# A change to a kernel

A Trainium2 kernel in raw Bass for eight cores. Each change is traced through the code before it is run; then its result is given, and at the end why.

## The inputs

From the reference program:

~~~python
kernel_name = 'mk_prb_d1_jaxref_2048_d8fb3e'
~~~

The reference program's inputs, by name, type and shape, before any split over the cores:

~~~text
L0_attn_q: float32 [4, 4096, 2048]
L0_attn_W_q: float32 [2048, 2048]
L0_attn_W_k: float32 [2048, 2048]
L0_attn_W_v: float32 [2048, 2048]
L0_attn_W_o: float32 [2048, 2048]
L0_ffn_w1: float32 [8192, 2048]
L0_ffn_b1: float32 [8192]
L0_ffn_ln_g: float32 [8192]
L0_ffn_ln_b: float32 [8192]
L0_ffn_w2: float32 [2048, 8192]
L0_ffn_b2: float32 [2048]
~~~

## The kernel

This version passes the check below. Parts that the changes do not touch are left out, as marked.

~~~python
import math
from contextlib import ExitStack
import numpy as np
import concourse.bass as bass
import concourse.mybir as mybir
from concourse.bass_utils import run_bass_kernel_spmd
F32 = mybir.dt.float32
BF16 = mybir.dt.bfloat16
FP8 = mybir.dt.float8e4
U8 = mybir.dt.uint8
AF = mybir.ActivationFunctionType
ALU = mybir.AluOpType
AX = mybir.AxisListType
MAGIC = 12582912.0
NEGBIG = -1.0e9
EPS = 1e-5
D = 2048
KV = 4096
OWN = 2048
INNER = 8192
DC = 16
NT = 32
NO = 16
SCALE = 1.0 / math.sqrt(D)
PE, DVE, ACT, POOL, SP = "pe", "dve", "act", "pool", "sp"
ENGS = (PE, DVE, ACT, POOL, SP)
class Prog:
    def __init__(self):
        self.nc = bass.Bass("TRN2", target_bir_lowering=False)
        self.q = {e: [] for e in ENGS}
        self.sems = {}
        self.cnt = {}
        self.passed = {e: {} for e in ENGS}
        self.phase = "0"
        self.dma_open = {}
        self.nbar = 0
    def sem(self, name):
        if name not in self.sems:
            self.sems[name] = self.nc.alloc_semaphore(name=name)
            self.cnt[name] = 0
        return self.sems[name]
    def bump(self, name, k):
        self.sem(name)
        self.cnt[name] += k
        return (name, self.cnt[name])
    def wait(self, eng, *toks):
        need = {}
        for t in toks:
            if t is not None and t[1] > need.get(t[0], 0):
                need[t[0]] = t[1]
        for name, v in need.items():
            if self.passed[eng].get(name, 0) < v:
                self.passed[eng][name] = v
                s = self.sem(name)
                self.q[eng].append(lambda e, s=s, v=v: e.wait_ge(s, v))
    def put(self, eng, fn, waits, sig=True):
        self.wait(eng, *waits)
        if not sig:
            self.q[eng].append(fn)
            return None
        tok = self.bump(f"{eng}_{self.phase}", 1)
        s = self.sems[tok[0]]
        self.q[eng].append(lambda e: fn(e).then_inc(s, 1))
        return tok
    def flush(self):
        todo = self.q
        self.q = {e: [] for e in ENGS}
        def run(items):
            def body(eng):
                for fn in items:
                    fn(eng)
            return body
# ... lines 73 to 77 left out
    def barrier(self, keep=()):
        for name, v in list(self.dma_open.items()):
            if name not in keep:
                self.wait(SP, (name, v))
                del self.dma_open[name]
        self.nbar += 1
        s, v = self.sem("bar"), 5 * self.nbar
        def stop(e):
            e.drain()
            e.nop().then_inc(s, 1)
            e.wait_ge(s, v)
        for eng in ENGS:
            self.q[eng].append(stop)
        self.flush()
    def dma(self, eng, slot, out, in_, *waits):
        self.wait(eng, *waits)
        tok = self.bump(slot, 16)
        self.dma_open[slot] = tok[1]
        s = self.sems[slot]
        self.q[eng].append(lambda e: e.dma_start(out=out, in_=in_).then_inc(s, 16))
        return tok
    def mm(self, out, lhsT, rhs, start, stop, *waits, sig=False):
        return self.put(PE, lambda e: e.matmul(out, lhsT, rhs, start=start, stop=stop), waits, sig)
    def tr(self, out, in_, ident, *waits, sig=False):
        return self.put(PE, lambda e: e.transpose(out, in_, ident), waits, sig)
    def act(self, out, in_, func, *waits, scale=1.0, bias=0.0, acc=None):
        return self.put(ACT, lambda e: e.activation(out, in_, func, bias=bias, scale=scale,
                                                    accum_out=acc), waits)
    def sgn8(self, out, in_, bias, *waits):
        return self.put(ACT, lambda e: e.activation(out, in_, AF.Sign, bias=bias, saturate=False),
                        waits)
    def acp(self, out, in_, *waits):
        return self.put(ACT, lambda e: e.copy(out, in_), waits)
    def vcp(self, out, in_, *waits):
        return self.put(DVE, lambda e: e.tensor_copy(out, in_), waits)
    def ts(self, out, in_, s1, s2, o1, o2, *waits):
        return self.put(DVE, lambda e: e.tensor_scalar(out, in_, s1, s2, o1, o2), waits)
    def ts1(self, out, in_, s1, o1, *waits):
        return self.put(DVE, lambda e: e.tensor_scalar(out, in_, s1, None, o1), waits)
    def tt(self, out, a, b, op, *waits):
        return self.put(DVE, lambda e: e.tensor_tensor(out, a, b, op), waits)
    def stt(self, out, a, s, b, o1, o2, *waits):
        return self.put(DVE, lambda e: e.scalar_tensor_tensor(out, a, s, b, o1, o2), waits)
    def red(self, out, in_, op, *waits, absv=False, neg=False):
        return self.put(DVE, lambda e: e.tensor_reduce(out, in_, axis=AX.X, op=op, negate=neg,
                                                       apply_absolute_value=absv), waits)
    def gtt(self, out, a, b, op, *waits):
        return self.put(POOL, lambda e: e.tensor_tensor(out, a, b, op), waits)
    def rcp(self, out, in_, *waits):
        return self.put(DVE, lambda e: e.reciprocal(out, in_), waits)
KB = 1024
R1, R2, R3, R4, BG, END = 0, 64 * KB, 136 * KB, 168 * KB, 186 * KB, 204 * KB
class Build(Prog):
    def declare(self):
        nc = self.nc
        def din(name, shape):
            return nc.dram_tensor(name, shape, F32, kind="ExternalInput").ap()
        def scr(name, shape, dt):
            return nc.dram_tensor(name, shape, dt, kind="Internal").ap()
# ... lines 137 to 146 left out
        self.b2_in = din("b2_in", [128, D])
# ... lines 148 to 150 left out
        self.y = nc.dram_tensor("y", [OWN, D], F32, kind="ExternalOutput").ap()
# ... lines 152 to 155 left out
        self.wq_scr = [scr("w1q_scr", [32, 128, 4096], FP8), scr("w2q_scr", [32, 128, 4096], FP8)]
        self.base_scr = scr("base_scr", [NO, 128, D], F32)
    def at(self, name, cols, dt, off):
        return self.nc.alloc_sbuf_tensor_at(name, [128, cols], dt, offset=self.org + off).ap()
    def banks(self, st, names, dts=None):
        out = []
        for n in names:
            dt = BF16 if n.startswith("T") else F32
            out.append(st.enter_context(self.nc.psum_tensor(n, [128, 1024 if dt == BF16 else 512],
                                                            dt)).ap())
        return out
    def init(self, st):
        nc = self.nc
        self.org = (nc.sbuf_base + 31) // 32 * 32
        off = [0]
        def const(name, cols, dt):
            size = cols * (2 if dt == BF16 else 4)
            t = self.at(name, cols, dt, off[0])
            off[0] += (size + 31) // 32 * 32
            return t
        self.ident = const("ident", 128, BF16)
        self.mask = const("mask", 256, F32)
        self.onesf = const("onesf", 128, F32)
# ... lines 179 to 185 left out
        self.RS = const("RS", 32, F32)
        self.NB = const("NB", 32, F32)
        self.QS = const("QS", 16, F32)
        self.BST = [const(f"BST{i}", 24, F32) for i in range(2)]
        self.DQ = const("DQ", 16, F32)
        self.D2 = const("D2", 16, F32)
        self.HS = [const(f"HS{i}", 32, F32) for i in range(2)]
        assert off[0] <= 3904
        self.org += 3904
        assert self.org + END <= nc.sbuf_usable_end
        self.WS = [self.at(f"WS{i}", 1024, F32, BG + 4 * KB * i) for i in range(4)]
        self.WS += [self.at(f"WS{4 + i}", 1024, F32, R4 + o * KB) for i, o in enumerate((8, 12, 4, 8))]
        self.O8 = [self.at(f"O8_{i}", 2048, FP8, o) for i, o in enumerate((BG + 16 * KB, R4 + 2 * KB))]
        identf = self.at("identf", 128, F32, R4)
        a = self.dma(SP, "i0", identf, self.ident_in)
        b = self.dma(SP, "i1", self.mask, self.mask_in)
        self.phase = "k"
        self.put(DVE, lambda e: e.memset(self.eps, EPS), ())
        self.put(DVE, lambda e: e.memset(self.nmag, -MAGIC), ())
        self.put(DVE, lambda e: e.memset(self.onesf, 1.0), ())
        self.c_tok = self.vcp(self.ident, identf, a, b)
        for eng in (ACT, PE, SP):
            self.wait(eng, self.c_tok)
    def tick(self, rate):
        self.due += rate
        while self.due >= 1.0:
            self.due -= 1.0
            if self.bg_n < self.bg_max:
                next(self.bg, None)
    def mean(self, wi):
        m = self.wm[wi]
        t = self.red(m[:, 3:4], self.absacc, ALU.add, self.stat_tok)
        t = self.mm(self.mean_ps[:, 0:1], self.onesf, m[:, 3:4], True, True, t, *self.mean_w, sig=True)
        t = self.ts(m[:, 0:1], self.mean_ps[:, 0:1], 1.0 / (D * INNER), 1e-5, ALU.mult, ALU.max, t)
        self.mean_rd = t
        self.mean_tok = self.rcp(m[:, 1:2], m[:, 0:1], t)
    def background(self):
        units = [(k, wi, u) for wi in range(2) for k in "sq" for u in range(128)]
        src = (self.w1_in, self.w2_in)
        ld, d, sto, in_buf = {}, {}, {}, {}
        self.loaded = 0
        ENG = {ACT: "a", POOL: "p", SP: "s"}
        self.wq_tok = [[[] for _ in range(32)] for _ in range(2)]
        self.bg_end = []
        def refill():
            while self.spare and self.loaded < len(units):
                n = self.loaded
                self.loaded += 1
                b, toks = self.spare.pop(0)
                _, wi, u = units[n]
                in_buf[n] = b
                ld[n] = self.dma(self.bg_eng, f"wl{ENG[self.bg_eng]}{b}", self.WS[b],
                                 src[wi][u // 2][:, (u % 2) * 1024:(u % 2 + 1) * 1024], *toks)
        def release(n, t):
            b = in_buf[n]
            if b in self.retire:
                self.retire.remove(b)
                self.retired[b] = t
            else:
                self.spare.append((b, (t,)))
            refill()
        def sign(n):
            _, wi, u = units[n]
            b = u // 2 % 2
            t = self.sgn8(self.O8[b][:, u % 2 * 1024:(u % 2 + 1) * 1024], self.WS[in_buf[n]], self.nmag,
                          d[n], sto.get(b), *self.o8_w)
            self.o8_w = ()
            release(n, t)
            if u % 2:
                sto[b] = self.dma(self.bg_eng, f"wst{ENG[self.bg_eng]}{b}",
                                  self.wq_scr[wi][u // 4][:, b * 2048:(b + 1) * 2048].bitcast(U8),
                                  self.O8[b].bitcast(U8), t)
                self.wq_tok[wi][u // 4].append(sto[b])
            self.bg_end = [t, *sto.values()]
        refill()
        yield
        for n, (kind, wi, u) in enumerate(units):
            if kind == "s":
                if u == 0 and n:
                    sign(n - 1)
                w = self.WS[in_buf[n]]
                t = self.act(w, w, AF.Abs, ld[n], acc=self.absacc[:, u:u + 1])
                release(n, t)
                self.stat_tok = t
            else:
                if u == 0:
                    self.mean(wi)
                w = self.WS[in_buf[n]]
                d[n] = self.ts(w, w, self.wm[wi][:, 1:2], MAGIC, ALU.mult, ALU.add, ld[n],
                               self.mean_tok)
                if u:
                    sign(n - 1)
            self.bg_n = n + 1
            yield
        sign(len(units) - 1)
    def phase_kq(self):
        st = ExitStack()
        W = [self.at(f"WKQ{j}", 4096, BF16, R2 + 8 * KB * j) for j in range(8)]
        T1 = [self.at("RT1a", 1024, F32, R2 + 64 * KB), self.at("RT1b", 1024, F32, R1 + 56 * KB)]
        T2 = [self.at("RT2a", 1024, F32, R2 + 68 * KB), self.at("RT2b", 1024, F32, R1 + 60 * KB)]
        XT = [self.at(f"XT{i}", 8192, BF16, R3 + 16 * KB * i) for i in range(2)]
        XA = [self.at(f"XA{i}", D, F32, R1 + 8 * KB * i) for i in range(4)]
        XN = [self.at(f"XN{i}", D, BF16, R1 + (32 + 4 * i) * KB) for i in range(3)]
        XQ = self.at("XQ", D, BF16, R1 + 44 * KB)
        XQT = [self.at(f"XQT{i}", D, BF16, R1 + (48 + 4 * i) * KB) for i in range(2)]
        TR = [self.at(f"TR{i}", 1024, F32, R4 + 4 * KB * i) for i in range(3)]
        KO = [self.at(f"KO{i}", 1024, BF16, R4 + (12 + 2 * i) * KB) for i in range(3)]
        self.QT = [self.at(f"QT{g}", 8192, BF16, R1 + 16 * KB * g) for g in range(4)]
        KP = [st.enter_context(self.nc.psum_tensor(f"KP{i}", [128, 1024], F32)).ap()
              for i in range(3)]
        TP = self.banks(st, ["TP0", "TP1"])
        MV, SD, RS, NB, QS = self.MV, self.SD, self.RS, self.NB, self.QS
# ... lines 298 to 302 left out
        pair_t, rope_mul, rope_t, ko_st, tr_ld, w_ld, xo_ld = {}, {}, {}, {}, {}, {}, {}
        own = lambda t: t % 2 == 0
        def load(t):
            if t < NT:
                xa_ld[t] = self.dma(SP, f"xa{t % 4}", XA[t % 4], self.x_in[t], xa_free.get(t - 4))
        def step_a(t):
            x = XA[t % 4]
            bst = self.BST[t % 2]
            for c in range(4):
                s = self.put(DVE, lambda e, c=c: e.bn_stats(bst[:, 6 * c:6 * c + 6],
                                                            x[:, 512 * c:512 * c + 512]),
                             (xa_ld[t],) if c == 0 else ())
            aggr[t] = self.put(DVE, lambda e: e.bn_aggr(MV[:, 2 * t:2 * t + 2], bst), (s,))
            rs_t[t] = self.act(SD[:, t:t + 1], MV[:, 2 * t + 1:2 * t + 2], AF.Sqrt, aggr[t],
                               bias=self.eps)
# ... lines 318 to 333 left out
        def step_c(t):
            i = t // 2
            x, q = XA[t % 4], QS[:, 8 * (i % 2):8 * (i % 2) + 8]
            a = self.red(q[:, 2:3], x, ALU.max, t32[t], absv=True)
            r = self.rcp(q[:, 3:4], SD[:, t:t + 1], r2_t[t])
            m = self.ts(self.amax[:, i:i + 1], q[:, 2:3], q[:, 3:4], 1e-5, ALU.mult, ALU.max, a, r)
            v = self.rcp(q[:, 4:5], self.amax[:, i:i + 1], m)
            s = self.ts(q[:, 5:6], q[:, 4:5], q[:, 3:4], 127.0, ALU.mult, ALU.mult, v)
            z = self.ts(x, x, q[:, 5:6], MAGIC, ALU.mult, ALU.add, s, xn_t[t])
            xq_t[t] = self.act(XQ, x, AF.Identity, z, xq_pe[0], bias=self.nmag)
            xa_free[t] = xq_t[t]
            load(t + 4)
        def transposes(src, dst, ready, *w):
            for h in range(2):
                for d in range(8):
                    pe = self.tr(TP[h][:, d * 128:(d + 1) * 128],
                                 src[:, (h * 8 + d) * 128:(h * 8 + d + 1) * 128], self.ident,
                                 ready, tp_free[h], sig=(d == 7))
                tp_free[h] = self.acp(dst[:, h * 1024:(h + 1) * 1024], TP[h], pe, *w)
            return pe, tp_free[1]
        def step_p(t):
            b = t // 4
            dst = XT[b % 2][:, (t % 4) * 2048:(t % 4 + 1) * 2048]
            xn_pe[t], xt_t[t] = transposes(XN[t % 3], dst, xn_t[t], pair_t.get(8 * (b - 2) + 7),
                                           xo_st.get(t - 8))
            if own(t):
                xo_st[t] = self.dma(SP, f"xos{t // 2 % 4}", self.xo_scr[t // 2], dst, xt_t[t])
        def step_q(t):
            i = t // 2
            xq_pe[0], ev = transposes(XQ, XQT[i % 2], xq_t[t], xqt_st.get(i - 2))
            xqt_st[i] = self.dma(SP, f"xqs{i % 2}", self.xq_scr[i], XQT[i % 2], ev)
        def trig(s):
            if s < 96:
                tr_ld[s] = self.dma(SP, f"tr{s % 3}", TR[s % 3], self.tr_in[s], rope_mul.get(s - 3))
        def xo_load(g):
            b = 8 + g
            for z in range(4):
                i = 4 * g + z
                t = 2 * i
                xo_ld[b, z] = self.dma(SP, f"xol{b % 2}{z}", XT[b % 2][:, z * 2048:(z + 1) * 2048],
                                       self.xo_scr[i], xo_st[t], pair_t[8 * (b - 2) + 7],
                                       *(xo_st[4 * (b - 2) + y] for y in (0, 2) if b < 10))
# ... lines 376 to 388 left out
        def rope(s):
# ... lines 390 to 407 left out
            else:
                qo = self.QT[b - 8][:, j * 1024:(j + 1) * 1024]
                gone = ()
                if s == 64:
                    gone = (rope_t[63], xn_pe[31], xq_pe[0], xn_t[31], xq_t[30], xn_st[29], xn_st[30],
                            xn_st[31], xqt_st[14], xqt_st[15])
                self.tt(qo[:, 0:512], t1[:, 0:512], t2[:, 512:1024], ALU.subtract, a, m, *gone)
                rope_t[s] = self.tt(qo[:, 512:1024], t2[:, 0:512], t1[:, 512:1024], ALU.add)
            trig(s + 3)
        for t in range(4):
            load(t)
        for j in range(8):
            w_ld[j, False] = self.dma(POOL, f"wkq{j}", W[j], self.wk_in[j],
                                      xa_ld[3] if j > 1 else None)
        for s in range(3):
            trig(s)
        plan = {}
        for t in range(NT):
            s0 = 2 * t - 11
            plan.setdefault(s0, []).append((step_a, t))
            plan.setdefault(s0 + 1, []).append((step_b, t))
            plan.setdefault(s0 + 2, []).append((step_p, t))
            if own(t):
                plan.setdefault(s0 + 2, []).append((step_c, t))
                plan.setdefault(s0 + 3, []).append((step_q, t))
        for s in range(min(plan), 96):
            if s >= 0:
                pair(s)
            for fn, t in plan.get(s, ()):
                fn(t)
            if s >= 0:
                if s >= 55 and s % 8 == 7 and s // 8 < 10:
                    xo_load(s // 8 - 6)
                rope(s)
            if s == 3:
                next(self.bg)
            elif s > 3:
                self.tick(1.1 if s < 64 else 2.0)
        while self.bg_n < 128:
            next(self.bg)
        self.pair_t, self.rope_t, self.ko_st, self.xn_st, self.xqt_st = pair_t, rope_t, ko_st, xn_st, xqt_st
        e = [rope_mul[93], rope_mul[94], rope_mul[95]]
        self.bank = [e[0], e[0], e[1], e[1], e[2], e[2], tp_free[0], tp_free[1]]
        self.o8_w = (e[0],)
        for b in (4, 5):
            self.spare.append((b, (e[2], ko_st[61], ko_st[62], ko_st[63])))
        st.close()
    def pieces(self):
        order = [("x", 0, q) for q in range(8)]
        order += [("x", e, q) for e in (1, 2, 3) for q in (6, 7, 5, 4, 3, 2, 1, 0)]
        order += [("v", v, 0) for v in range(16)]
        order += [("o", e, q) for e in range(4) for q in range(4)]
        self.order = order[::-1]
        self.U = [self.at(f"U{i}", 2048, BF16, R3 + 4 * KB * i) for i in range(8)]
        self.u_at, self.u_ld = {}, {}
        self.left = {}
    def fetch(self, slot, *waits):
        if not self.order:
            return
        kind, e, q = self.order[-1]
        if kind == "o" and slot > 5:
            self.left[slot] = waits
            return
        p = self.order.pop()
        dst = self.U[slot]
        if kind != "x":
            src = self.wv_in[e] if kind == "v" else self.wo_in[4 * e + q]
            tok = self.dma(POOL, f"uw{slot}", dst, src, *waits)
        else:
            src = self.xn_scr[4 * q:4 * q + 4, :, e * 512:(e + 1) * 512].rearrange("k p c -> p k c")
            dst = dst.rearrange("p (k c) -> p k c", k=4)
            tok = self.dma(SP, f"u{slot}", dst, src, *waits, *(self.xn_st[4 * q + z] for z in range(4)))
        self.u_at[p], self.u_ld[p] = slot, tok
    def phase_att(self):
        self.phase = "a"
        st = ExitStack()
        B = self.banks(st, [f"AT{i}" for i in range(8)])
        bank = self.bank
        QT = self.QT
        KBL = [self.at(f"KB{i}", 8192, BF16, R3 + 16 * KB * i) for i in range(2)]
        po = [0, 6 * KB, 20 * KB, 42 * KB]
        P = [self.at(f"P{g}", (8 * g + 6) * 512, BF16, R2 + po[g]) for g in range(4)]
        NBM, LB, CC = [self.at(n, 128, F32, R4 + 4 * KB + 512 * k)
                       for k, n in enumerate(("NBM", "LB", "CC"))]
        SS = self.at("SS", 64, F32, R4 + 4 * KB + 1536)
        DT = [self.at(f"DT{i}", 128, BF16, R4 + 6 * KB + 256 * i) for i in range(4)]
        self.AXT = self.at("AXT", 16 * 2048, BF16, R1)
        AXT = self.AXT
        s_bank, p_bank = (6, 7, 0, 1), (2, 3)
        kb_ld, kb_pe, exp_t, rc_t, dt_pe, pt_ev = {}, {}, {}, {}, {}, {}
        nS, ndt, nev = [0], [0], [0]
        todo, due = [], []
        self.mean_ps, self.mean_w, self.bg_max, self.bg_eng = B[2], [bank[2]], 512, POOL
        def kload(n):
            deps = [self.ko_st[8 * n + j] for j in range(8)]
            free = (self.pair_t[87], self.pair_t[95])[n] if n < 2 else kb_pe[n - 2]
            kb_ld[n] = self.dma(SP, f"kb{n % 2}", KBL[n % 2], self.kt_scr[n], free, *deps)
        def pdst(i, kb, n):
            g, il = i // 4, i % 4
            if kb <= 2 * g:
                v = P[g][:, kb * 2048:(kb + 1) * 2048].rearrange("p (k c) -> p k c", c=512)
                return v[:, 0:n, il * 128:(il + 1) * 128]
            b = (8 * g + 4) * 512
            v = P[g][:, b:b + 1024].rearrange("p (k c) -> p k c", c=256)
            return v[:, 0:n, (il - 2) * 128:(il - 1) * 128]
        def unit(kb, i):
            g, il = i // 4, i % 4
            w = min(512, 128 * (2 * i + 2) - 512 * kb)
            z = s_bank[nS[0] % 4]
            nS[0] += 1
            S = B[z]
            for d in range(DC):
                c = (d // 2) * 1024 + (d % 2) * 512
                t = self.mm(S[:, 0:w], QT[g][:, c + il * 128:c + il * 128 + 128],
                            KBL[kb % 2][:, c:c + w], d == 0, d == DC - 1,
                            self.rope_t[71 + 8 * g], kb_ld[kb], bank[z], sig=(d == DC - 1))
            kb_pe[kb] = t
            col = i * 8 + kb
            if kb == i // 2:
                off = 256 * i - 512 * kb
                t = self.tt(S[:, off:off + 256], S[:, off:off + 256], self.mask, ALU.add, t)
            t = self.red(NBM[:, col:col + 1], S[:, 0:w], ALU.max, t, neg=True)
            bank[z] = exp_t[i] = self.act(pdst(i, kb, w // 128),
                                          S[:, 0:w].rearrange("p (k c) -> p k c", c=128), AF.Exp, t,
                                          bias=NBM[:, col:col + 1], acc=LB[:, col:col + 1])
        def final(i):
            k, c0, ss = i // 2 + 1, i * 8, SS[:, 4 * i:4 * i + 4]
            a = self.red(ss[:, 0:1], NBM[:, c0:c0 + k], ALU.min, exp_t[i])
            b = self.act(CC[:, c0:c0 + k], NBM[:, c0:c0 + k], AF.Exp, a, scale=-1.0, bias=ss[:, 0:1])
            c = self.tt(LB[:, c0:c0 + k], LB[:, c0:c0 + k], CC[:, c0:c0 + k], ALU.mult, b)
            c = self.red(ss[:, 1:2], LB[:, c0:c0 + k], ALU.add, c)
            c = self.rcp(ss[:, 2:3], ss[:, 1:2], c)
            rc_t[i] = self.ts1(CC[:, c0:c0 + k], CC[:, c0:c0 + k], ss[:, 2:3], ALU.mult, c)
        def ptrans(i):
            for kb in range(i // 2 + 1):
                n = min(4, 2 * i + 2 - 4 * kb)
                m = ndt[0]
                ndt[0] += 1
                dt, z, col = DT[m % 4], p_bank[m % 2], i * 8 + kb
                t = self.ts1(dt, self.ident, CC[:, col:col + 1], ALU.mult, rc_t[i], dt_pe.get(m - 4))
                v = pdst(i, kb, n)
                for k in range(n):
                    dt_pe[m] = self.mm(B[z][:, k * 128:(k + 1) * 128], v[:, k, :], dt, True, True, t,
                                       exp_t[i], bank[z], sig=(k == n - 1))
                src = B[z][:, 0:n * 128].rearrange("p (k c) -> p k c", c=128)
                bank[z] = (self.acp if m % 2 else self.vcp)(v, src, dt_pe[m])
                pt_ev[i, m % 2] = bank[z]
                yield
        def sprinkle(n):
            while n and todo:
                if next(todo[0], todo) is todo:
                    todo.pop(0)
                else:
                    n -= 1
        kload(0)
        kload(1)
        for kb in range(8):
            for i in range(2 * kb, 16):
                unit(kb, i)
                if i < 2 * kb + 2:
                    final(i)
                    due.append((nS[0] + 2, ptrans(i)))
                while due and due[0][0] <= nS[0]:
                    todo.append(due.pop(0)[1])
                sprinkle(1 if kb < 3 else 2 if kb < 6 else 4)
                self.tick(1.45)
                if kb == 0 and i == 0:
                    bank[2] = self.mean_rd
            if kb < 6:
                kload(kb + 2)
        for z in range(8):
            self.fetch(z, kb_pe[6 + z // 4])
        def attx(e, g, idx):
            set_ = ((4, 5, 6, 7), (0, 1, 2, 3))[idx % 2]
            ready = [t for i in range(4 * g, 4 * g + 4) for t in (pt_ev.get((i, 0)), pt_ev.get((i, 1)))]
            kbs = [2 * g, 2 * g + 1] + list(range(2 * g - 1, -1, -1))
            for y, kb in enumerate(kbs):
                p = ("x", e, kb)
                U = self.U[self.u_at[p]]
                for k in range(4):
                    kc = 4 * kb + k
                    off = 128 * max(0, (kc - 8 * g) // 2)
                    if kb <= 2 * g:
                        mov = P[g][:, kc * 512 + off:(kc + 1) * 512]
                    else:
                        c = (8 * g + 4) * 512 + k * 256
                        mov = P[g][:, c + off - 256:c + 256]
                    for d in range(4):
                        stop = y == len(kbs) - 1 and k == 3
                        t = self.mm(B[set_[d]][:, off:512],
                                    U[:, k * 512 + d * 128:k * 512 + (d + 1) * 128], mov,
                                    y == 0 and k == 0, stop, self.u_ld[p], bank[set_[d]], *ready,
                                    sig=(stop or (k == 3 and d == 3)))
                        if stop:
                            dst = AXT[:, (e * 4 + d) * 2048 + g * 512:(e * 4 + d) * 2048 + (g + 1) * 512]
                            bank[set_[d]] = (self.acp if d % 2 else self.vcp)(dst, B[set_[d]], t)
                            self.ax_ev[d % 2] = bank[set_[d]]
                    sprinkle(2)
                if (g == 3 if e == 0 else kb >= 2 * g):
                    self.fetch(self.u_at[p], t)
                self.tick(1.5)
# ... lines 609 to 617 left out
    def phase_ffn(self):
# ... lines 619 to 623 left out
        AXT = self.AXT
        AVT = self.at("AVT", 16 * 2048, BF16, R2)
        H = [self.at(f"H{i}", INNER, F32, R1 + 32 * KB * i) for i in range(2)]
        Q2T = [self.at(f"Q2T{i}", 64 * 256, BF16, R2 + 32 * KB * i) for i in range(2)]
        QB = [self.at(f"QB{i}", 2048, BF16, R2 + (64 + 4 * i) * KB) for i in range(2)]
        JK = self.at("JK", 1024, BF16, R4)
        DQ, D2, HS = self.DQ, self.D2, self.HS
        XQ = [self.at(f"XQF{i}", D, BF16, R4 + (4 + 4 * i) * KB) for i in range(2)]
        B1 = [self.at(f"B1_{i}", 512, F32, R4 + (12 + 2 * i) * KB) for i in range(2)]
        BA = [self.at(f"BA{i}", 512, F32, R4 + 16 * KB + 2 * KB * i) for i in range(2)]
        B2 = self.at("B2", 512, F32, R4 + 16 * KB)
        XR = [self.at(f"XR{i}", 512, F32, o) for i, o in
              enumerate((R2 + 64 * KB, R4 + 12 * KB, R4 + 14 * KB))]
        BS = [self.at(f"BS{i}", 512, F32, R2 + (66 + 2 * i) * KB) for i in range(3)]
        W1A = [self.at(f"W1A{i}", 4096, FP8, o) for i, o in
               enumerate((R2 + 64 * KB, R2 + 68 * KB, R3 + 24 * KB, R3 + 28 * KB))]
        W1B = [self.at(f"W1B{i}", 4096, FP8, BG + 2 * KB + 4 * KB * i) for i in range(4)]
        W2 = [self.at(f"W2_{i}", 4096, FP8, R3 + 4 * KB * i) for i in range(4)]
        GB = [self.at(f"GB{i}", 1024, F32, R3 + (16 + 4 * i) * KB) for i in range(4)]
        NW2 = 4
        f1_free = {0: self.bank[2], 1: self.bank[3]}
        tp_free = [self.bank[0], self.bank[1]]
        yp_free = {z: self.bank[4 + z] for z in range(4)}
        ax_ev = list(self.ax_ev)
        self.mean_ps, self.mean_w = F1[0], [f1_free[0]]
        ny = [0]
        av_pe, av_ev = {}, {}
        w1_ld, w1_pe = {}, {}
        def w1load(k, *w):
            if k < 256:
                buf = (W1A if k < 32 else W1B)[k % 4]
                w1_ld[k] = self.dma(SP, f"w1{k % 4}", buf, self.wq_scr[0][k % 32],
                                    w1_pe.get(k - 4) if k % 32 or k > 32 else None,
                                    *self.wq_tok[0][k % 32], *w)
        self.bg_eng = SP
        for v in range(16):
            p = ("v", v, 0)
            U = self.U[self.u_at[p]]
            if v == 13:
                self.retire = {4, 5}
            for g in range(4):
                n = ny[0] % 4
                ny[0] += 1
                for d in range(DC):
                    t = self.mm(YP[n], U[:, d * 128:(d + 1) * 128],
                                AXT[:, d * 2048 + g * 512:d * 2048 + (g + 1) * 512], d == 0,
                                d == DC - 1, self.u_ld[p], *ax_ev, yp_free[n], sig=(d == DC - 1))
                yp_free[n] = av_ev[g] = self.acp(AVT[:, v * 2048 + g * 512:v * 2048 + (g + 1) * 512],
                                                 YP[n], t)
                self.tick(1.45)
            av_pe[v] = t
            self.fetch(self.u_at[p], t)
        f1_free[0] = self.mean_rd
        w1load(0, av_pe[0])
        w1load(1, av_pe[0])
        w1load(2, *self.left[6])
        w1load(3, *self.left[7])
        dq_t = self.ts(DQ, self.amax, self.wm[0][:, 0:1], 1.0 / 127.0, ALU.mult, ALU.mult)
        b1_ld, b1_free, xq_ld, xq_pe = {}, {}, {}, {}
        w2_ld, w2_pe, ba_ld, y_t, y_st = {}, {}, {}, {}, {}
        h_free, hsq = {}, {}
        gb_ld, gb_free, qb_pe = {}, {}, {}
        q2_pe, q2_ev, d2_t, b_st = {}, {}, {}, {}
        nf, nq, nyo = [0], [0], [0]
        jk = [None]
        yorder = [(2 * g + z, e) for g in range(8) for e in range(4) for z in range(2)]
        def xload(i, *w):
            if i < NO:
                xq_ld[i] = self.dma(SP, f"xqf{i % 2}", XQ[i % 2], self.xq_scr[i], xq_pe.get(i - 2),
                                    self.xqt_st[i], *w)
        def w2load(k, *w):
            if k < 256:
                w2_ld[k] = self.dma(SP, f"w2{k % NW2}", W2[k % NW2], self.wq_scr[1][k % 32],
                                    w2_pe.get(k - NW2), *self.wq_tok[1][k % 32], *w)
        def b1load(n, *w):
            if n < 128:
                c = n % 16
                b1_ld[n] = self.dma(POOL, f"b1{n % 2}", B1[n % 2], self.b1_in[:, c * 512:(c + 1) * 512],
                                    b1_free.get(n - 2), *w)
        gbuf = lambda n: 2 + n % 2 if n < 16 else n % 4
        def gbload(n, *w):
            if n < 128:
                c = (n % 16) // 2
                src = (self.g_in, self.be_in)[n % 2][:, c * 1024:(c + 1) * 1024]
                gb_ld[n] = self.dma(POOL, f"gb{gbuf(n)}", GB[gbuf(n)], src, gb_free.get(gbuf(n)), *w)
        def baload(n, *w):
            if n < 64:
                i, e = yorder[n]
                ba_ld[n] = self.dma(POOL, f"ba{n % 2}", BA[n % 2],
                                    self.base_scr[i][:, e * 512:(e + 1) * 512], y_st.get(n - 2),
                                    b_st[i, e], *w)
        def ffn1(g, fill):
            grp = (2 * g, 2 * g + 1)
            for c in range(16):
                n = 16 * g + c
                bk = {i: (2 * n + i) % 2 for i in grp}
                for z in range(2):
                    k = 2 * n + z
                    wbuf = (W1A if k < 32 else W1B)[k % 4]
                    for i in grp:
                        m = bk[i]
                        for d in range(8):
                            dd = 8 * z + d
                            t = self.mm(F1[m], XQ[i % 2][:, dd * 128:(dd + 1) * 128],
                                        wbuf[:, d * 512:(d + 1) * 512], dd == 0, dd == 15,
                                        w1_ld[k], xq_ld[i], f1_free[m], sig=(d == 7))
# ... lines 730 to 755 left out
        def pass2(g):
# ... lines 757 to 808 left out
            def quant(u):
                i, q = units[u]
                hq = H[i % 2][:, q * 2048:(q + 1) * 2048]
                n = nq[0] + u
                a = self.ts(hq, hq, HS[i % 2][:, 27:28], MAGIC, ALU.mult, ALU.add, s_t[i])
                qt[u] = self.ts1(QB[n % 2], hq, MAGIC, ALU.subtract, a, qb_pe.get(n - 2), *self.qb_w)
                self.qb_w = ()
                h_free[i % 2, q] = qt[u]
# ... lines 817 to 819 left out
            for u in range(8):
# ... lines 821 to 823 left out
                for z in range(2):
# ... lines 825 to 829 left out
                    tp_free[z] = self.acp(q2[:, o:o + 8, i % 2, :],
                                          TP[z].rearrange("p (o q) -> p o q", q=128), t,
                                          q2_pe.get(g - 2))
                    q2_ev[g] = tp_free[z]
                    qb_pe[n] = t
                if u < 6:
                    quant(u + 2)
                yield
                if g < 7:
                    yield
            nq[0] += 8
        def ffn2(g, fill):
            at = None
            for e in range(4):
                for rz in range(8):
                    k = 32 * g + 8 * e + rz
                    for t in range(2):
# ... lines 847 to 849 left out
                        for o in range(8):
                            oc = 8 * rz + o
                            pe = self.mm(YP[bk], Q2T[g % 2][:, oc * 256 + t * 128:oc * 256 + t * 128 + 128],
                                         W2[k % NW2][:, o * 512:(o + 1) * 512], oc == 0, oc == 63,
                                         w2_ld[k], q2_ev[g], yp_free[bk], sig=(o == 7))
                        w2_pe[k] = pe
                        if rz == 7:
                            y_t[n] = self.stt(BA[n % 2], YP[bk], D2[:, i:i + 1], BA[n % 2], ALU.mult,
                                              ALU.add, pe, ba_ld[n], d2_t[i])
                            yp_free[bk] = y_t[n]
                            y_st[n] = self.dma(POOL, f"yo{n % 2}",
                                               self.y[i * 128:(i + 1) * 128, e * 512:(e + 1) * 512],
                                               BA[n % 2], y_t[n])
                            baload(n + 2)
                    w2load(k + NW2)
                    if at != "ready" or (g == 6 and 8 * e + rz > 26):
                        at = next(fill, None)
                        if g == 6 and at is None:
                            at = "ready" if 8 * e + rz > 18 else None
            q2_pe[g] = pe
        assert not self.retire
        gone = [self.retired[4], self.retired[5]]
        xload(0, *gone)
        xload(1, *gone)
        b1load(0, *gone)
        b1load(1, *gone)
        def ticks(rate):
            while True:
                self.tick(rate)
                yield
        self.qb_w = ()
        ffn1(0, ticks(0.75))
        f1_end = w1_pe[31]
        xr_ld, xr_free = {}, {}
        cells = [(e, i) for e in range(4) for i in range(NO)]
        def xrload(n, *w):
            if n < 64:
                e, i = cells[n]
                xr_ld[n] = self.dma(SP, f"xr{n % 3}", XR[n % 3],
                                    self.x_in[2 * i][:, e * 512:(e + 1) * 512], xr_free.get(n - 3), *w)
        for n in range(3):
            xrload(n, f1_end, b1_free[15])
        gbload(0, f1_end)
        gbload(1, f1_end)
        self.bg_eng = ACT
        for b in (6, 7):
            self.spare.append((b, (f1_end, *gone)))
        fill = pass2(0)
        normed = False
        b2_ld = self.dma(SP, "b2", B2, self.b2_in[:, 0:512])
        for n, (e, i) in enumerate(cells):
            bk = ny[0] % 4
            ny[0] += 1
            for v in range(16):
                p = ("o", e, v // 4)
                t = self.mm(YP[bk], AVT[:, v * 2048 + i * 128:v * 2048 + i * 128 + 128],
                            self.U[self.u_at[p]][:, (v % 4) * 512:(v % 4 + 1) * 512], v == 0, v == 15,
                            self.u_ld[p], av_ev[i // 4], yp_free[bk], sig=(v == 15 or i == 15))
                if i == 15 and v % 4 == 3:
                    self.fetch(self.u_at[p], t)
            yp_free[bk] = self.tt(BS[n % 3], YP[bk], XR[n % 3], ALU.add, t, xr_ld[n],
                                  b_st.get(cells[n - 3][::-1] if n > 2 else None), f1_end)
            xr_free[n] = yp_free[bk]
            a = self.tt(BS[n % 3], BS[n % 3], B2, ALU.add, yp_free[bk], b2_ld)
            b_st[i, e] = self.dma(SP, f"bs{n % 3}", self.base_scr[i][:, e * 512:(e + 1) * 512],
                                  BS[n % 3], a)
            xrload(n + 3)
            if i == 15 and e < 3:
                b2_ld = self.dma(SP, "b2", B2, self.b2_in[:, (e + 1) * 512:(e + 2) * 512], a)
            if n > 3 and n % 2 == 0 and not normed:
                normed = next(fill) == "normed"
            if n == 48:
                self.retire = {6, 7}
            if n < 58:
                self.tick(0.8)
        assert normed
        o_end = [t, a, b_st[13, 3], b_st[14, 3], b_st[15, 3]]
        for _ in self.bg:
            pass
        assert not self.retire
        for i in (2, 3):
            xload(i, self.retired[6], self.retired[7])
        for k in range(32, 36):
            w1load(k, *self.bg_end)
        for n in (16, 17):
            b1load(n, *o_end)
# ... lines 936 to 939 left out
        for n in range(2):
            baload(n, *o_end, *self.bg_end)
        self.qb_w = (b_st[13, 3], b_st[14, 3], b_st[15, 3])
        next(fill)
        ffn1(1, fill)
        for _ in fill:
# ... lines 946 to 948 left out
            ffn2(g, fill)
            if g < 6:
                ffn1(g + 2, fill)
            for _ in fill:
                pass
        self.barrier()
        st.close()
    def build(self):
        self.declare()
        self.due, self.bg_n, self.bg_max = 0.0, 0, 128
        self.bg_eng, self.spare = ACT, [(b, ()) for b in range(4)]
        self.retire, self.retired = set(), {}
        st = ExitStack()
        with st:
            with self.nc.Block() as block:
                self.block = block
                self.init(st)
                self.bg = self.background()
                self.phase_kq()
                self.pieces()
                self.phase_att()
                self.phase_ffn()
        return self.nc
def lay_out(inputs):
    x = np.asarray(inputs["L0_attn_q"], dtype=np.float32)
    f = lambda n: np.asarray(inputs[n], dtype=np.float32)
    perm = np.concatenate([np.arange(0, D, 2), np.arange(1, D, 2)])
    def pairs(w):
        w = w[:, perm].reshape(16, 128, 2, 8, 128)
        return np.ascontiguousarray(w.transpose(3, 1, 0, 2, 4).reshape(8, 128, 4096))
# ... lines 979 to 986 left out
    w2 = np.ascontiguousarray(w2.reshape(64, 128, 2048))
    rep = lambda v: np.ascontiguousarray(np.broadcast_to(v[None, :], (128, v.shape[0])))
    b1, g, be, b2 = (rep(f(n)) for n in ("L0_ffn_b1", "L0_ffn_ln_g", "L0_ffn_ln_b", "L0_ffn_b2"))
    inv = 1.0 / (10000.0 ** (np.arange(0, D, 2, dtype=np.float64) / D))
    ang = np.outer(np.arange(KV, dtype=np.float64), inv)
    cos, sin = np.cos(ang).T, np.sin(ang).T
    ident = np.eye(128, dtype=np.float32)
    tri = np.tril(np.ones((128, 128), np.float32))
    causal = np.where(tri > 0, 0.0, np.float32(NEGBIG)).astype(np.float32)
    def trig(rows, scale):
        n = len(rows) // 512
        c = (cos[:, rows] * scale).astype(np.float32).reshape(8, 128, n, 512)
        s = (sin[:, rows] * scale).astype(np.float32).reshape(8, 128, n, 512)
        t = np.concatenate([c, s], axis=3).transpose(2, 0, 1, 3)
        return np.ascontiguousarray(t.reshape(8 * n, 128, 1024))
# ... lines 1002 to 1011 left out
    for core in range(2 * x.shape[0]):
# ... lines 1013 to 1020 left out
def kernel(**inputs):
    maps, owners = lay_out(inputs)
    nc = Build().build()
    res = run_bass_kernel_spmd(nc, maps, core_ids=list(range(len(maps))))
    x = inputs["L0_attn_q"]
    out = np.empty((x.shape[0], KV, D), dtype=np.float32)
    for core, r in enumerate(res.results):
        bi, own = owners[core]
        out[bi][own] = r["y"]
    return out
~~~

## The check

Each version is built for the chip and then run in the instruction-level simulator with its race detector on. The run must end, and the outputs must be finite and agree with the reference within bounds. A version can fail by a data race, a semaphore race, a deadlock, NaN or inf, wrong values, a read of memory that it has not written, or a refusal by the build. The simulator fills memory that was never written with NaN and refuses most reads of bytes that still belong to an earlier tile.

## Change 1, to the kernel above

~~~diff
--- before.py
+++ after.py
@@ -195,7 +195,8 @@
         assert self.org + END <= nc.sbuf_usable_end
         self.WS = [self.at(f"WS{i}", 1024, F32, BG + 4 * KB * i) for i in range(4)]
         self.WS += [self.at(f"WS{4 + i}", 1024, F32, R4 + o * KB) for i, o in enumerate((8, 12, 4, 8))]
-        self.O8 = [self.at(f"O8_{i}", 2048, FP8, o) for i, o in enumerate((BG + 16 * KB, R4 + 2 * KB))]
+        self.O8 = [self.at(f"O8_{i}", 2048, FP8, o) for i, o in
+                   enumerate((BG + 16 * KB, R4 + 2 * KB, R4, R4 + 16 * KB))]
         identf = self.at("identf", 128, F32, R4)
         a = self.dma(SP, "i0", identf, self.ident_in)
         b = self.dma(SP, "i1", self.mask, self.mask_in)
@@ -219,10 +220,16 @@
         t = self.ts(m[:, 0:1], self.mean_ps[:, 0:1], 1.0 / (D * INNER), 1e-5, ALU.mult, ALU.max, t)
         self.mean_rd = t
         self.mean_tok = self.rcp(m[:, 1:2], m[:, 0:1], t)
+    def o8_retire(self):
+        for b, toks in [f for f in self.o8_free if f[0] in self.o8_gone]:
+            self.o8_free.remove((b, toks))
+            self.o8_gone.remove(b)
+            self.o8_end[b] = toks
     def background(self):
         units = [(k, wi, u) for wi in range(2) for k in "sq" for u in range(128)]
         src = (self.w1_in, self.w2_in)
-        ld, d, sto, in_buf = {}, {}, {}, {}
+        ld, d, in_buf = {}, {}, {}
+        ob = [0]
         self.loaded = 0
         ENG = {ACT: "a", POOL: "p", SP: "s"}
         self.wq_tok = [[[] for _ in range(32)] for _ in range(2)]
@@ -246,17 +253,21 @@
             refill()
         def sign(n):
             _, wi, u = units[n]
-            b = u // 2 % 2
+            toks = ()
+            if u % 2 == 0:
+                ob[0], toks = self.o8_free.pop(0)
+            b, h = ob[0], u // 2 % 2
             t = self.sgn8(self.O8[b][:, u % 2 * 1024:(u % 2 + 1) * 1024], self.WS[in_buf[n]], self.nmag,
-                          d[n], sto.get(b), *self.o8_w)
-            self.o8_w = ()
+                          d[n], *toks)
             release(n, t)
             if u % 2:
-                sto[b] = self.dma(self.bg_eng, f"wst{ENG[self.bg_eng]}{b}",
-                                  self.wq_scr[wi][u // 4][:, b * 2048:(b + 1) * 2048].bitcast(U8),
-                                  self.O8[b].bitcast(U8), t)
-                self.wq_tok[wi][u // 4].append(sto[b])
-            self.bg_end = [t, *sto.values()]
+                s = self.dma(self.bg_eng, f"wst{ENG[self.bg_eng]}{b}",
+                             self.wq_scr[wi][u // 4][:, h * 2048:(h + 1) * 2048].bitcast(U8),
+                             self.O8[b].bitcast(U8), t)
+                self.wq_tok[wi][u // 4].append(s)
+                self.o8_free.append((b, (s,)))
+                self.o8_retire()
+            self.bg_end = [t, *(t for _, k in self.o8_free for t in k)]
         refill()
         yield
         for n, (kind, wi, u) in enumerate(units):
@@ -448,7 +459,8 @@
         self.pair_t, self.rope_t, self.ko_st, self.xn_st, self.xqt_st = pair_t, rope_t, ko_st, xn_st, xqt_st
         e = [rope_mul[93], rope_mul[94], rope_mul[95]]
         self.bank = [e[0], e[0], e[1], e[1], e[2], e[2], tp_free[0], tp_free[1]]
-        self.o8_w = (e[0],)
+        tail = (*e, ko_st[61], ko_st[62], ko_st[63])
+        self.o8_free = [(0, ()), (1, tail), (2, tail), (3, tail)]
         for b in (4, 5):
             self.spare.append((b, (e[2], ko_st[61], ko_st[62], ko_st[63])))
         st.close()
@@ -490,11 +502,11 @@
         NBM, LB, CC = [self.at(n, 128, F32, R4 + 4 * KB + 512 * k)
                        for k, n in enumerate(("NBM", "LB", "CC"))]
         SS = self.at("SS", 64, F32, R4 + 4 * KB + 1536)
-        DT = [self.at(f"DT{i}", 128, BF16, R4 + 6 * KB + 256 * i) for i in range(4)]
+        DT = [self.at(f"DT{i}", 128, BF16, R4 + 6 * KB + 256 * i) for i in range(8)]
         self.AXT = self.at("AXT", 16 * 2048, BF16, R1)
         AXT = self.AXT
-        s_bank, p_bank = (6, 7, 0, 1), (2, 3)
-        kb_ld, kb_pe, exp_t, rc_t, dt_pe, pt_ev = {}, {}, {}, {}, {}, {}
+        s_bank, p_bank = (6, 7, 0, 1, 4, 5), (2, 3)
+        kb_ld, kb_pe, exp_t, rc_t, dt_t, dt_pe, pt_ev = {}, {}, {}, {}, {}, {}, {}
         nS, ndt, nev = [0], [0], [0]
         todo, due = [], []
         self.mean_ps, self.mean_w, self.bg_max, self.bg_eng = B[2], [bank[2]], 512, POOL
@@ -513,7 +525,7 @@
         def unit(kb, i):
             g, il = i // 4, i % 4
             w = min(512, 128 * (2 * i + 2) - 512 * kb)
-            z = s_bank[nS[0] % 4]
+            z = s_bank[nS[0] % 6]
             nS[0] += 1
             S = B[z]
             for d in range(DC):
@@ -538,20 +550,31 @@
             c = self.red(ss[:, 1:2], LB[:, c0:c0 + k], ALU.add, c)
             c = self.rcp(ss[:, 2:3], ss[:, 1:2], c)
             rc_t[i] = self.ts1(CC[:, c0:c0 + k], CC[:, c0:c0 + k], ss[:, 2:3], ALU.mult, c)
+        def diag(i, kb):
+            m, col = ndt[0], i * 8 + kb
+            ndt[0] += 1
+            dt_t[i, kb] = m, self.ts1(DT[m % 8], self.ident, CC[:, col:col + 1], ALU.mult, rc_t[i],
+                                      dt_pe.get(m - 8))
         def ptrans(i):
-            for kb in range(i // 2 + 1):
+            blocks = range(i // 2 + 1)
+            for kb in blocks[:2]:
+                diag(i, kb)
+            yield
+            for kb in blocks:
                 n = min(4, 2 * i + 2 - 4 * kb)
-                m = ndt[0]
-                ndt[0] += 1
-                dt, z, col = DT[m % 4], p_bank[m % 2], i * 8 + kb
-                t = self.ts1(dt, self.ident, CC[:, col:col + 1], ALU.mult, rc_t[i], dt_pe.get(m - 4))
+                m, t = dt_t[i, kb]
+                y = nev[0] % 2
+                nev[0] += 1
+                dt, z = DT[m % 8], p_bank[y]
                 v = pdst(i, kb, n)
                 for k in range(n):
                     dt_pe[m] = self.mm(B[z][:, k * 128:(k + 1) * 128], v[:, k, :], dt, True, True, t,
                                        exp_t[i], bank[z], sig=(k == n - 1))
                 src = B[z][:, 0:n * 128].rearrange("p (k c) -> p k c", c=128)
-                bank[z] = (self.acp if m % 2 else self.vcp)(v, src, dt_pe[m])
-                pt_ev[i, m % 2] = bank[z]
+                bank[z] = (self.acp if y else self.vcp)(v, src, dt_pe[m])
+                pt_ev[i, y] = bank[z]
+                if kb + 2 < len(blocks):
+                    diag(i, kb + 2)
                 yield
         def sprinkle(n):
             while n and todo:
@@ -566,7 +589,9 @@
                 unit(kb, i)
                 if i < 2 * kb + 2:
                     final(i)
-                    due.append((nS[0] + 2, ptrans(i)))
+                    due.append((nS[0] + 3, ptrans(i)))
+                    if len(todo) + len(due) < 4:
+                        next(due[-1][1])
                 while due and due[0][0] <= nS[0]:
                     todo.append(due.pop(0)[1])
                 sprinkle(1 if kb < 3 else 2 if kb < 6 else 4)
@@ -660,7 +685,8 @@
             p = ("v", v, 0)
             U = self.U[self.u_at[p]]
             if v == 13:
-                self.retire = {4, 5}
+                self.retire, self.o8_gone = {4, 5}, {2, 3}
+                self.o8_retire()
             for g in range(4):
                 n = ny[0] % 4
                 ny[0] += 1
@@ -685,7 +711,8 @@
         gb_ld, gb_free, qb_pe = {}, {}, {}
         q2_pe, q2_ev, d2_t, b_st = {}, {}, {}, {}
         nf, nq, nyo = [0], [0], [0]
-        jk = [None]
+        assert not self.o8_gone
+        jk = [self.o8_end[2][0]]
         yorder = [(2 * g + z, e) for g in range(8) for e in range(4) for z in range(2)]
         def xload(i, *w):
             if i < NO:
@@ -868,7 +895,7 @@
                             at = "ready" if 8 * e + rz > 18 else None
             q2_pe[g] = pe
         assert not self.retire
-        gone = [self.retired[4], self.retired[5]]
+        gone = [self.retired[4], self.retired[5], *self.o8_end[2], *self.o8_end[3]]
         xload(0, *gone)
         xload(1, *gone)
         b1load(0, *gone)
@@ -896,7 +923,7 @@
             self.spare.append((b, (f1_end, *gone)))
         fill = pass2(0)
         normed = False
-        b2_ld = self.dma(SP, "b2", B2, self.b2_in[:, 0:512])
+        b2_ld = self.dma(SP, "b2", B2, self.b2_in[:, 0:512], *gone)
         for n, (e, i) in enumerate(cells):
             bk = ny[0] % 4
             ny[0] += 1
@@ -958,6 +985,7 @@
         self.due, self.bg_n, self.bg_max = 0.0, 0, 128
         self.bg_eng, self.spare = ACT, [(b, ()) for b in range(4)]
         self.retire, self.retired = set(), {}
+        self.o8_gone, self.o8_end = set(), {}
         st = ExitStack()
         with st:
             with self.nc.Block() as block:
~~~

### Trace

**Step 1. The diff by hunk.**
- `self.O8`: two more 2 KiB FP8 buffers, at R4 and R4+16 KB.
- `o8_retire`: new, uses `o8_free`, `o8_gone` and `o8_end`.
- `background`/`sign`: the buffer comes from `o8_free`. Stores signal `wst{a,p,s}{0..3}`, and `bg_end` is rebuilt.
- End of `phase_kq`: `o8_w` gives way to `o8_free` with `tail` tokens.
- `phase_att`: DT 4 to 8 tiles, `s_bank` gains banks 4 and 5, `dt_t` is new.
- `unit`: modulus 6.
- `diag`/`ptrans`: diagonals are built two blocks ahead in `DT[m % 8]`. The evacuation bank comes from `nev`.
- Main loop: delay +3, generators primed when `len(todo) + len(due) < 4`.
- `phase_ffn`: O8_2 and O8_3 retire at v == 13. `jk`, `gone` and the first B2 load get their tokens.
- `build`: initial sets.

**Step 2. O8 space.** R4 is 168 KB. O8_2 takes R4..+2 KB, O8_1 +2..+4, and O8_3 +16..+18, which ends at BG. During kq these lie under TR0 and KO2. Could a sign come before those are dead? `bg_max` is 128 until att, and units 0..127 are all kind "s" with no `sign(n - 1)` among them. The first sign on buffers 1 to 3 waits on `tail`, which holds `rope_mul[93..95]` and `ko_st[61..63]`. That covers the last user of each TR and KO slot, as far as the printed lines show.

**Step 3. O8 rotation.** Can `o8_free.pop(0)` find an empty list? One buffer is out at a time and at least two remain after retirement, so no. Can two stores share a semaphore in flight? The next store of buffer b waits for sign `t`, and the even sign waited on `*toks`, the previous store. The Trainium skill's DMA page ("one semaphore per in-flight slot") is satisfied.

**Step 4. O8 retirement.** From v == 13, twelve ticks of 1.45 give about 17 units, so a buffer in use comes back, and `assert not self.o8_gone` holds. JK lies over O8_2 and its first wait is `jk[0]`; its first use is in the omitted part of ffn1. B2 over O8_3 waits on `*gone`. XQF and B1 do not overlap O8_2 or O8_3.

**Step 5. Banks 4 and 5.** `self.bank` gives both `e[2]`, `rope_mul[95]`. Each matmul waits on `bank[z]`, and `bank[z]` becomes the exp token. attx later waits on `bank[set_[d]]`. Bank 2 is still first used by `mean`: a primed generator issues only diagonals before its first yield, so no p_bank write precedes `bank[2] = self.mean_rd`. `pt_ev[i, y]` still keeps the last copy of each engine.

**Step 6. DT size.** 8 x 256 bytes from R4+6 KB ends at R4+8 KB, exactly where WS4 begins. No overlap.

**Step 7. The DT guard.** `diag` waits on `dt_pe.get(m - 8)`. That entry exists only once the matmul of m-8 has been emitted in Python. Numbers are given when diagonals are built, while matmuls run generator by generator. Can m be built before the matmul of m-8 is emitted? Then `get` returns None and nothing guards the slot.

**Step 8. First trips.** kb = 0 has 16 units, and p0 and p1 take m0 and m1. kb = 1: p2 takes m2,3 and p3 takes m4,5; both are finished by nS 23. kb = 2: m6..m11, finished by nS 39. kb = 3: m12..m19, finished by 49. kb = 4 starts at nS 53: m20..m29, finished by 60. Each guard finds its entry, for example m28 finds m20.

**Step 9. kb = 5, nS 61..66.** p10 primes m30,31 and p11 primes m32,33. At nS 64 p10 adds m34,35; at 65 it adds m36,37; at 66 its blocks 4 and 5 run. p11 is untouched.

**Step 10. kb = 6, nS 67..70.** At nS 67 todo is [p10 spent, p11] and due is [p12]: length 3, so p12 primes m38,39. Sprinkle 4 runs p11 blocks 0..3 and builds m40..m43. At nS 68 the length is again 3, so p13 primes m44 and m45 (slots 4 and 5). Sprinkle ends p11. At nS 70 p12 enters todo, its blocks 0..3 run, and m46..m49 are built. Guards m38..m41 all exist.

**Step 11. kb = 7, nS 71.** todo is [p12], due is [p13, p14]: length 3, so p14 primes m50,51. p13 moves to todo (71 <= 71). Sprinkle 4:
- p12 block 4 runs, then `diag(12, 6)` takes m52, slot 4. `dt_pe.get(44)` is None, because p13 has issued nothing. DT[4], holding the diagonal of (13, 0), is overwritten.
- p12 blocks 5 and 6 run. Block 6 waits on the m52 token.
- p13 block 0 runs, reading DT[4] under the token of m44. PE has already passed m52, so this read is ordered after the overwrite and takes the scale of (12, 6): a wrong value.
- then `diag(13, 2)` takes m53, slot 5. `dt_pe.get(45)` is None, as block 1 of p13 comes only in the next sprinkle.

**Step 12. Is m53 ordered with the read of m45?** The DVE write m53 waits on `rc_t[13]` only. At nS 72 the PE matmul of (13, 1) reads DT[5] and waits on the m45 token, `exp_t[13]` and `bank[z]`. That bank was last drained by p12 block 6, issued on its engine before m53 was built; the evacuation of p13 block 0 also precedes m53 and belongs to the other bank. In between, PE runs the matmuls of `unit(7, 15)`, which wait on an older exp of their bank, emitted before m53. So PE never waits on a DVE count that includes m53, and m53 never waits for that matmul. A write and a read of the same 256 bytes per partition are unordered. The Trainium skill's overview says engines run in parallel and meet only through semaphores.

**Step 13. Other places.** Waits name only tokens already issued in program order, so no cycle forms. Operands of the added instructions are of the same kinds as before.

**Step 14. Weighing.** The two faults traced above share one cause. The overwritten diagonal of (13, 0) gives finite wrong results, visible only at the comparison. The unordered pair m53 against the matmul of (13, 1) is present on every schedule and is met during the run by the race detector. The forecast is a data race on DT[5], with wrong values behind it.

Verdict before the run: it fails with a data race (chance of passing: 3 in 100).

### Result

The version failed with a data race.

~~~text
RaceCondition: Single-core race (core 0)
READ(DT5_134) without proper synchronization with prior op WRITE(DT5_134) which is DVE instruction #940, but this READ is only synchronized with DVE instructions through #939.
Prior Instruction I-21298 : DVE TensorScalarPtr out=[dt.bfloat16@DT5_134_set:[[128, 128], [1, 128]]] in=[dt.bfloat16@ident_44_set:[[128, 128], [1, 128]], dt.float32@CC_127_set+106:[[128, 128], [1, 1]]] op0=AluOpType.mult reverse0=False op1=AluOpType.bypass reverse1=False apply_transpose=False is_tensor_scalar_addr=False is_scalar_tensor_tensor=False is_tensor_tensor_scan=False negate_second_output=False  update:S[dve_a]++1
Current Instruction I-5638 :  PE Matmult out=[dt.float32@AT2_set:[[512, 128], [1, 128]]] in=[dt.bfloat16@DT5_134_set:[[128, 128], [1, 128]], dt.bfloat16@P3_124_set+2176:[[15360, 128], [1, 128]]] start_tensor_calc=True stop_tensor_calc=True tile_size=(128, 128) tile_position=(0, 0) 
~~~

## Trying a fix

Step 12 found this fault. DVE #940 writes `DT5` from `CC` column 106, which is (13, 2), or m53; I-5638 reads `P3` at 2176, which is (13, 1) and still needs m45. Step 11's `DT[4]` loss shares the guard `dt_pe.get(m - 8)`. Slots must be taken only after their readers are issued.

~~~diff
--- before.py
+++ after.py
@@ -508,5 +508,5 @@
         s_bank, p_bank = (6, 7, 0, 1, 4, 5), (2, 3)
         kb_ld, kb_pe, exp_t, rc_t, dt_t, dt_pe, pt_ev = {}, {}, {}, {}, {}, {}, {}
-        nS, ndt, nev = [0], [0], [0]
+        nS, nev, dt_free = [0], [0], list(range(8))
         todo, due = [], []
         self.mean_ps, self.mean_w, self.bg_max, self.bg_eng = B[2], [bank[2]], 512, POOL
@@ -552,8 +552,7 @@
             rc_t[i] = self.ts1(CC[:, c0:c0 + k], CC[:, c0:c0 + k], ss[:, 2:3], ALU.mult, c)
         def diag(i, kb):
-            m, col = ndt[0], i * 8 + kb
-            ndt[0] += 1
-            dt_t[i, kb] = m, self.ts1(DT[m % 8], self.ident, CC[:, col:col + 1], ALU.mult, rc_t[i],
-                                      dt_pe.get(m - 8))
+            m, col = dt_free.pop(0), i * 8 + kb
+            dt_t[i, kb] = m, self.ts1(DT[m], self.ident, CC[:, col:col + 1], ALU.mult, rc_t[i],
+                                      dt_pe.get(m))
         def ptrans(i):
             blocks = range(i // 2 + 1)
@@ -566,9 +565,10 @@
                 y = nev[0] % 2
                 nev[0] += 1
-                dt, z = DT[m % 8], p_bank[y]
+                dt, z = DT[m], p_bank[y]
                 v = pdst(i, kb, n)
                 for k in range(n):
                     dt_pe[m] = self.mm(B[z][:, k * 128:(k + 1) * 128], v[:, k, :], dt, True, True, t,
                                        exp_t[i], bank[z], sig=(k == n - 1))
+                dt_free.append(m)
                 src = B[z][:, 0:n * 128].rearrange("p (k c) -> p k c", c=128)
                 bank[z] = (self.acp if y else self.vcp)(v, src, dt_pe[m])
~~~

A slot returns to `dt_free` only after its last matmul is issued, so `dt_pe.get(m)` holds the last reader's token at every reuse. The new risk is an empty list. Each started generator holds at most two diagonals, and priming needs fewer than four queued, so at most three are started and six slots held. Waits still name earlier tokens, so no cycle forms. A hidden fault in the `O8` changes remains possible, since some readers there are left out. Chance of passing: 88 in 100.

The patched version passed the check.

The patch cures the fault: a tile re-enters `dt_free` only after its last matmul is issued, so `dt_pe.get(m)` names that reader. It gives up no part of the change, neither the early diagonals nor the eight tiles. The run confirms the whole version in the simulator; it was not run on a chip, and the `O8`, bank and delay hunks were not tested alone.

## Why change 1 failed

The deciding rule comes from the code: a `.get` guard protects a slot only if the use it looks up has already been emitted when the guard is read. The earlier kernel had `dt_pe.get(m - 4)` too, but built each diagonal just before its own matmuls, so from m = 4 on the entry always existed, and the first four builds had no earlier user to wait for.

A chip is harmed. The Trainium skill's architecture page says engines run in parallel unless a semaphore orders them, and the code shows none here.

The trace in hindsight. The forecast of a data race on DT[5] was right. Step 12 decided it, on the numbering of steps 9 to 11, which a recount bears out. Forty-nine blocks precede p13, so (13, 0) uses bank 3 and (13, 1) bank 2, last drained by the copy of (12, 6), as step 12 has it.

The second fault, m52 overwriting the diagonal of (13, 0) in `DT[4]`, follows from the code but was not shown by the failing run. The patched version does not have it: a tile whose matmuls have not been emitted is not in `dt_free`, so the tile that holds the diagonal of (13, 0) cannot be handed out at that point.

Step 2 rests partly on left-out lines of `rope` and `pair`, and step 4 on those of `ffn1` for JK. The patched version keeps those hunks and met no fault there in the check.

To carry over. When a ring slot's guard is looked up with `.get(m - depth)` and a change builds entries ahead across interleaved generators, number builds and uses separately and check that the guarding use is already emitted at every build that reuses a slot, especially for a generator primed and left waiting.
